# A change to a kernel

A Trainium2 kernel in raw Bass. Each change is traced through the code before it is run; then its result is given, and at the end why.

## The inputs

From the reference program:

~~~python
kernel_name = 'mk_adaln_attn_ffn_d1_seqx_r8_23c13e'
~~~

The reference program's inputs, by name, type and shape:

~~~text
x: float32 [32, 32, 256]
cond_2048: float32 [32, 256]
L0_cond_ada_w: float32 [256, 1536]
L0_cond_ada_b: float32 [1536]
L0_cond_qkv_w: float32 [256, 6144]
L0_cond_qkv_b: float32 [6144]
L0_cond_out_w: float32 [2048, 256]
L0_cond_out_b: float32 [256]
L0_cond_ffn_w1: float32 [256, 1024]
L0_cond_ffn_b1: float32 [1024]
L0_cond_ffn_w2: float32 [1024, 256]
L0_cond_ffn_b2: float32 [256]
L0_attn_Wz: float32 [256, 256]
L0_attn_bz: float32 [256]
L0_attn_Wn: float32 [256, 256]
L0_attn_bn: float32 [256]
L0_cond2_coupling: float32 [256, 256]
L0_cond2_bias: float32 [256]
L0_ffn_Wr: float32 [16, 256]
L0_ffn_br: float32 [16]
L0_ffn_W1: float32 [1024, 256]
L0_ffn_W2: float32 [256, 1024]
~~~

## The kernel

This version passes the check below. Parts that the changes do not touch are left out, as marked.

~~~python
from contextlib import ExitStack
import concourse.bass as bass
from concourse import mybir
ALU = mybir.AluOpType
ACT = mybir.ActivationFunctionType
F32 = mybir.dt.float32
F16 = mybir.dt.float16
BF16 = mybir.dt.bfloat16
AX_X = mybir.AxisListType.X
P = 128
B, T, D = 32, 32, 256
N = B * T
KB = D // P
H, DH = 16, 128
QUAD = 4
NQUAD = H // QUAD
HALF = N // 2
NH = N // HALF
G = N // P
NB4 = P // T
MLP = 4 * D
MB = MLP // P
NBLK, TOPK = 16, 4
LN_EPS = 1e-6
# ... lines 25 to 47 left out
SHIFT1, SCALE1, GATE1, SHIFT2, SCALE2, GATE2 = range(6)
NBANK = 5
# ... lines 50 to 52 left out
USE_OUT = [[28, 29, 32, 37], [33, 34, 38, 39]]
USES_PER_PASS = 40
CSCALE = 64.0
# ... lines 56 to 62 stand in the diff
        def sem(name):
            return ctx.enter_context(nc.semaphore(name))
        bank = [ctx.enter_context(nc.psum_tensor(f"bank{i}", [P, 512], F32)) for i in range(NBANK)]
        score = ctx.enter_context(nc.psum_tensor("score", [P, 2, 512], F32))
        spare = ctx.enter_context(nc.psum_tensor("spare", [P, 512], F32))
        x_sb = sb("x_sb", [P, KB, N])
        cond_sb = sb("cond_sb", [P, KB, B])
# ... lines 70 to 72 left out
        wqk_sb = sb("wqk_sb", [P, QUAD, KB, 2, DH])
        wv_sb = sb("wv_sb", [P, KB, QUAD * DH])
        wo_sb = sb("wo_sb", [P, QUAD, D])
# ... lines 76 to 80 left out
        coup_rest = sb("coup_rest", [P, KB, D])
# ... lines 82 to 85 left out
        ones = sb("ones", [P, P])
        ident = sb("ident", [P, P], BF16)
        ident32 = sb("ident32", [P, P])
        ada = sb("ada", [P, 6, KB, B])
# ... lines 90 to 96 stand in the diff
        x1 = sb("x1", [P, KB, N])
        big = sb("big", [P, 2 * 4096])
# ... lines 99 to 107 stand in the diff
        tok_rstd = sb("tok_rstd", [P, G])
        tok_tmp = sb("tok_tmp", [P, G])
        ao_pair = ao_sb[:].rearrange("p j n -> p (j n)").bitcast(F16).rearrange("p (j c n) -> p j c n", j=QUAD, c=2)
        x1_pair = x1[:].rearrange("p k n -> p (k n)").bitcast(F16).rearrange("p (c k n) -> p c k n", c=2, k=KB)
# ... lines 112 to 114 left out
        wo_pair = pairs_sb[:, 4096:6144].rearrange("p (c j n) -> p c j n", c=2, j=QUAD)
# ... lines 116 to 119 left out
        sc = sb("sc", [P, G, T])
        pe_ = sb("pe_", [P, G, T])
        pn = sb("pn", [P, G, T])
# ... lines 123 to 130 stand in the diff
        tz = sb("tz", [P, HALF])
        tz_of = (tz[:], var[:, 0])
# ... lines 133 to 138 stand in the diff
        zb = square[:, 1]
        f1_pair = wqk_sb[:].rearrange("p j k w d -> p (j k w d)").bitcast(F16).rearrange("p (c n) -> p c n", c=2)
        f2_parts = (wv_sb[:].rearrange("p k n -> p (k n)").bitcast(F16), wo_sb[:].rearrange("p j n -> p (j n)").bitcast(F16))
        w1_pair = f2_sb[:].rearrange("p m n -> p (m n)").bitcast(F16).rearrange("p (c n) -> p c n", c=2)
        w2_pair = f1_sb[:].rearrange("p k n -> p (k n)").bitcast(F16).rearrange("p (c n) -> p c n", c=2)
        h_half = big[:, 0:MB * P].rearrange("p (a n) -> p a n", a=2)
# ... lines 145 to 153 stand in the diff
        qs = sb("qs", [P, 3, KB, B])
        ps = sb("ps", [P, KB * B])
# ... lines 156 to 161 left out
        sq = sb("sq", [P, KB * B])
# ... lines 163 to 175 left out
        def v_(name, j=None):
            a, b = VEC[name]
            return vec[:, a:b] if j is None else vec[:, a + j:a + j + 1]
# ... lines 179 to 181 left out
        ada2_summed = sem("ada2_summed")
        ada1_read = sem("ada1_read")
        ada2_ready = sem("ada2_ready")
        ident32_ready = sem("ident32_ready")
        tok_var_ready = sem("tok_var_ready")
        tok_std_ready = sem("tok_std_ready")
# ... lines 188 to 191 left out
        qk_loaded = [sem(f"qk_loaded{j}") for j in range(QUAD)]
        v_loaded = sem("v_loaded")
        o_loaded = sem("o_loaded")
# ... lines 195 to 205 stand in the diff
        act_step = sem("act_step")
        full = [sem(f"full{i}") for i in range(NBANK)]
        free = [sem(f"free{i}") for i in range(NBANK)]
# ... lines 209 to 216 left out
        high_placed = sem("high_placed")
        ptx_ready = sem("ptx_ready")
# ... lines 219 to 228 stand in the diff
        hid_high_ready = sem("hid_high_ready")
        hid_low_ready = sem("hid_low_ready")
        coup_ready = sem("coup_ready")
        x3_ready = sem("x3_ready")
# ... lines 233 to 256 left out
        coupled = sem("coupled")
        p_ready = sem("p_ready")
# ... lines 259 to 267 stand in the diff
        FILL = {0: W2[24:30], 1: [("logits", 0)], 2: [("logits", 1)], 3: W2[30:38], 4: HID[0:8], 5: HID[8:16],
                6: HID[16:24], 7: MASK[0:4] + W2[38:42], 8: W2[42:48] + HID[24:27], 9: HID[27:35], 10: HID[35:43],
# ... lines 270 to 272 left out
        def bank_of(use):
            return use % NBANK
        def count_of(use, start=0):
            return start * (USES_PER_PASS // NBANK) + use // NBANK + 1
        NPAR = USES_PER_PASS // NBANK
        NSPLIT = len(SPLIT_ORDER)
# ... lines 279 to 285 left out
        def mlp_arrays(t):
# ... lines 287 to 290 left out
            hi, lo = ((f1_pair[:, 0], f1_pair[:, 1]), f2_parts, (w2_pair[:, 0], w2_pair[:, 1]),
                      (w1_pair[:, 0], w1_pair[:, 1]))[f]
            return w, hi[:, s], lo[:, s]
        class Own:
            def __init__(self, eng, semaphore):
                self.eng, self.sem, self.n, self.base = eng, semaphore, 0, 0
            def step(self, ins):
                ins.then_inc(self.sem, 1)
# ... lines 299 to 306 stand in the diff
        def _(sp):
            for n in range(G // 2):
                sp.dma_start(x_tok[:, 2 * n:2 * n + 2], xtok[:, 2 * n:2 * n + 2]).then_inc(x_loaded[n], 16)
            sp.dma_start(wqk_sb[:, 0], wqk[0]).then_inc(qk_loaded[0], 16)
            sp.dma_start(wv_sb[:], wv[0]).then_inc(v_loaded, 16)
            sp.dma_start(adaw_sb[:, :, 2 * D:], ada_w[:, :, 2 * D:]).then_inc(ada2_loaded, 16)
# ... lines 313 to 336 stand in the diff
            sp.wait_ge(stored, 16 * G)
        @block.gpsimd
        def _(pool):
# ... lines 340 to 343 left out
            own.wait()
# ... lines 345 to 355 left out
            def mlp_split_low(t):
                w, high_part, low_part = mlp_arrays(t)
                pool.wait_ge(mlp_high_ready, t + 1)
                nc.gpsimd.tensor_scalar(w, w, WSCALE, None, ALU.mult).then_inc(mlp_scaled, 1)
                pool.wait_ge(mlp_scaled, t + 1)
                nc.gpsimd.tensor_tensor(low_part, w, high_part, ALU.subtract).then_inc(mlp_split, 1)
            for i in range(NQUAD):
# ... lines 363 to 370 stand in the diff
                        s = slice(q * T, (q + 1) * T)
                        pool.wait_ge(high_placed, i * (QUAD * NB4) + NB4 * j + q + 1)
                        nc.gpsimd.tensor_tensor(ptx[s, 1, :, s], pt[s], ptx[s, 0, :, s], ALU.subtract
                                                ).then_inc(ptx_ready, 1)
                for t in range(NSPLIT):
                    split(t)
                    if t == 3:
                        pool.wait_ge(split_ready, i * NSPLIT + t + 1)
                        place_low(0)
                        pool.wait_ge(ptx_ready, i * (QUAD * NB4) + NB4)
                pool.wait_ge(split_ready, i * NSPLIT + NSPLIT)
                for j in range(1, QUAD):
# ... lines 383 to 389 stand in the diff
                pool.wait_ge(ptx_ready, i * (QUAD * NB4) + QUAD * NB4)
            pool.wait_ge(x1_ready, 2 * NH)
# ... lines 392 to 395 left out
        def _(act):
            own = Own(act, act_step)
# ... lines 398 to 416 stand in the diff
                    s = slice(h * HALF, (h + 1) * HALF)
                    act.wait_ge(normed, n * KB + k + 1)
                    nc.scalar.activation(x1_pair[:, 0, k, s], drive[:, k, s], ACT.Copy).then_inc(x1_high_ready, 1)
            def weights_high(i, t):
                w, pair = split_arrays(*SPLIT_ORDER[t])
                kind, part = SPLIT_ORDER[t]
# ... lines 423 to 525 left out
            def empty(use, dst, func, bias=0.0, scale=1.0):
# ... lines 527 to 545 stand in the diff
                        act.wait_ge(hid_low_ready, n - 1)
                    use = USE_F1[h] + m
                    empty(use, gelu_of[n % 2], ACT.Gelu, bias=v_("ffn_b1", m), scale=1.0 / WSCALE)
                    act.wait_ge(free[bank_of(use)], count_of(use) + 1)
# ... lines 550 to 628 left out
        def _(pe):
            def mm(dst, lhsT, rhs, start, stop, **kw):
                return nc.tensor.matmul(dst, lhsT, rhs, start=start, stop=stop, **kw)
            def parts3(dst, a, b):
                return sum3(dst, ((a, b),))
            def sum3(dst, operands, start=True, stop=True):
                for n, (a, b) in enumerate(operands):
                    mm(dst, a[:, 0], b[:, 0], start and n == 0, False)
# ... lines 637 to 652 stand in the diff
                        last = mm(dst[:, (c - first) * B:(c - first + 1) * B], adaw_sb[:, k, c * P:(c + 1) * P], cond_sb[:, k],
                                  k == 0, k == KB - 1)
                return last
            pe.wait_ge(small_loaded, 48)
            ada_chunks(spare, 0, 2 * KB).then_inc(ada_summed, 1)
            pe.wait_ge(ident32_ready, 1)
            for g in range(G):
                pe.wait_ge(tok_normed, g + 1)
                for k in range(KB):
                    last = nc.tensor.transpose(bank[g // 4 * KB + k][:, g % 4 * P:(g % 4 + 1) * P],
                                               x_norm[:, g, k * P:(k + 1) * P], ident32[:])
                    if g % 4 == 3:
# ... lines 665 to 671 stand in the diff
                    return bank[bank_of(use)]
                def taken(use):
                    pe.wait_ge(free[bank_of(use)], i * NPAR + count_of(use) + 1)
                def project(j):
                    pe.wait_ge(split_ready, i * NSPLIT + SPLIT_ORDER.index(("qk", j)) + 1)
                    weights = wqk_pair[:, j % 2].rearrange("p c (k w d) -> p c k w d", k=KB, w=2)
                    for h in range(NH):
                        pe.wait_ge(x1_ready, h + 1)
# ... lines 680 to 701 left out
                def mix(j):
# ... lines 703 to 705 left out
                    pe.wait_ge(ptx_ready, i * (QUAD * NB4) + NB4 * (j + 1))
                    for h in range(NH):
# ... lines 708 to 711 left out
                                          ptx[:, :, g])
# ... lines 713 to 719 stand in the diff
                            taken(USE_PV[j])
                            taken(USE_PV[j] + 1)
# ... lines 722 to 729 stand in the diff
                values(0, 1)
# ... lines 731 to 753 left out
            def fill(use):
                pe.wait_ge(free[bank_of(use)], count_of(use))
                return bank[bank_of(use)]
            def product(use, weights, rhs, nk):
                dst = fill(use)
# ... lines 759 to 771 stand in the diff
                if h == 0:
                    pe.wait_ge(mlp_split, 4)
                weights = f1_pair.rearrange("p c (k n) -> p c k n", k=KB)
                for m in range(MB):
                    dst = fill(USE_F1[h] + m)
                    sum3(dst[:], [(weights[:, :, k, m * P:(m + 1) * P], x1_pair[:, :, k, h * HALF:(h + 1) * HALF])
                                  for k in range(KB)]).then_inc(full[bank_of(USE_F1[h] + m)], 1)
            def output_layer(h):
# ... lines 780 to 785 left out
                for m, ob in order:
                    pe.wait_ge(hid_low_ready, h * MB + m + 1)
                    s = slice(m * D + ob * P, m * D + (ob + 1) * P)
                    hi, lo = (hid_pair[:, m, c, h * HALF:(h + 1) * HALF] for c in range(2))
# ... lines 790 to 792 left out
                    if m == MB - 1:
                        last.then_inc(full[bank_of(USE_F2[h] + ob)], 1)
            def gates(h):
                pe.wait_ge(x3_ready, (h + 1) * KB)
# ... lines 797 to 804 stand in the diff
            output_layer(1)
# ... lines 806 to 811 left out
            def drop(m):
                last = mm(bank[m // 4][:, m % 4 * P:(m % 4 + 1) * P], dropx[:, m * P:(m + 1) * P], ident[:], False, True,
                          skip_group_check=True)
                if m % 4 == 3:
                    last.then_inc(hidden_full, 1)
            def second_layer(part):
                m, ob, c = part // 6, part % 6 // 3, part % 3
                at = m * D + ob * P
# ... lines 820 to 888 left out
        def _(dve):
            own = Own(dve, dve_step)
            V = nc.vector
            V.memset(sq[:, 0:1], 0.0).then_inc(free[NBANK - 1], 1)
            V.memset(eps[:], LN_EPS).then_inc(eps_ready, 1)
            own.step(V.memset(lg[:, NBLK:], BIG))
            def mod(c, k, h):
                nb = HALF // T
# ... lines 897 to 940 stand in the diff
            for g in range(G):
                if g == 0:
                    own.wait()
# ... lines 944 to 964 left out
            def add_ada(src, first, last):
                return V.tensor_tensor(
                    ada[:, first:last].rearrange("p a k b -> p (a k) b"),
                    src[:, first * KB * B:last * KB * B].rearrange("p (a b) -> p a b", b=B),
                    v_("ada_b")[:, first * KB:last * KB].unsqueeze(2).broadcast_to([P, (last - first) * KB, B]), ALU.add)
# ... lines 970 to 973 left out
            for h in range(NH):
# ... lines 975 to 979 left out
                for k in range(KB):
                    dve.wait_ge(free[h * KB + k], 1)
                    V.tensor_tensor(tok(drive[:, k, s]), tok(drive[:, k, s]), mod(SHIFT1, k, h), ALU.add
                                    ).then_inc(normed, 1)
                for k in range(KB):
                    dve.wait_ge(x1_high_ready, h * KB + k + 1)
                    last = V.tensor_tensor(x1_pair[:, 1, k, s], drive[:, k, s], x1_pair[:, 0, k, s], ALU.subtract)
                    if k < KB - 1:
                        own.step(last)
# ... lines 989 to 999 stand in the diff
            for i in range(NQUAD):
                own.n, own.base = 0, i * STEPS + start
                for w, name in enumerate(("q_b", "k_b", "v_b")):
                    V.tensor_scalar(pass_b[:, w], vec[:, i * QUAD + VEC[name][0]:(i + 1) * QUAD + VEC[name][0]], WSCALE, None,
                                    ALU.mult).then_inc(bias_ready, 1)
# ... lines 1005 to 1014 left out
                def low_proj(j, k):
                    h, w = k // 2, k % 2
                    hi, lo = (qk_sb[:, j % 2, w, c, h * HALF:(h + 1) * HALF] for c in range(2))
# ... lines 1018 to 1042 left out
                def low_pv(j):
                    for h in range(NH):
                        hi, lo = (ao_pair[:, j, c, h * HALF:(h + 1) * HALF] for c in range(2))
# ... lines 1046 to 1055 stand in the diff
                low_values(2)
                normalise(0)
# ... lines 1058 to 1071 left out
                add_heads(0, 0)
                normalise(3)
# ... lines 1074 to 1105 stand in the diff
            def wait_full(use):
                dve.wait_ge(full[bank_of(use)], count_of(use))
            def residual(h):
                s = slice(h * HALF, (h + 1) * HALF)
                for ob in range(KB):
# ... lines 1111 to 1120 stand in the diff
                    n = h * KB + ob
                    use = USE_GRU[h] + 2 * ob
                    twice, four = npos[:], zb
                    dve.wait_ge(tn_ready, n + 1)
                    dve.wait_ge(free[bank_of(use)], count_of(use) + 1)
                    own.step(V.scalar_tensor_tensor(twice, nneg_of[n % 2], 1.0, nn_of[n % 2], ALU.add, ALU.add))
                    dve.wait_ge(free[bank_of(use + 1)], count_of(use + 1) + 1)
# ... lines 1128 to 1158 left out
            own.wait()
            own.step(V.tensor_copy(coup_parts[0][:], coup_rest[:]))
            own.wait()
            own.step(V.tensor_tensor(coup_parts[1][:], coup_rest[:], coup_parts[0][:], ALU.subtract))
            own.wait()
# ... lines 1164 to 1176 stand in the diff
            min_gru(0)
            residual(1)
            V.tensor_copy(qn[:], cond_sb[:]).then_inc(q_ready, 1)
# ... lines 1180 to 1330 left out
def kernel(**inputs):
# ... lines 1332 to 1340 left out
    arrays = {
        "xtok": a["x"].reshape(G, P, D).swapaxes(0, 1),
        "xT": rows(a["x"].transpose(2, 0, 1).reshape(D, N)),
        "condT": rows(a["cond_2048"].T),
        "ada_w": rows(a["L0_cond_ada_w"]),
# ... lines 1346 to 1351 stand in the diff
        "wo": a["L0_cond_out_w"].reshape(H, DH, D).transpose(1, 0, 2),
        "ffn_w1": rows(a["L0_cond_ffn_w1"]),
# ... lines 1354 to 1359 left out
        "w2T": rows(a["L0_ffn_W2"].T),
    }
# ... lines 1362 to 1367 stand in the diff
    got = r.results[0]["out_0_dram"].reshape(P, KB, T, B)
    return np.ascontiguousarray(got.transpose(3, 2, 1, 0).reshape(B, T, D))
~~~

## The check

Each version is built for the chip and then run in the instruction-level simulator with its race detector on. The run must end, and the outputs must be finite and agree with the reference within bounds. A version can fail by a data race, a semaphore race, a deadlock, NaN or inf, wrong values, a read of memory that it has not written, or a refusal by the build. The simulator fills memory that was never written with NaN and refuses most reads of bytes that still belong to an earlier tile.

## Change 1, to the kernel above

~~~diff
--- before.py
+++ after.py
@@ -56,7 +56,7 @@
 SPLIT_ORDER = [("qk", 0), ("v", 0), ("v", 1), ("qk", 1), ("qk", 2), ("o", 0), ("o", 1), ("qk", 3)]
 WSCALE = 16.0
 DROP = -2.0 ** 24
-def build(nc, xtok, xT, condT, ada_w, vecs, br, wqk, wv, wo, ffn_w1, ffn_w2, wzT, wnT, coupT, wrT, w1T, w2T, out):
+def build(nc, xtok, xT, condT, ada_w, vecs, gate_b, out_b, gate_rows, br, wqk, wv, wo, ffn_w1, ffn_w2, wzT, wnT, coupT, wrT, w1T, w2T, out):
     with ExitStack() as ctx:
         def sb(name, shape, dt=F32):
             return ctx.enter_context(nc.sbuf_tensor(name, shape, dt))
@@ -90,7 +90,6 @@
         centred = sb("centred", [P, KB, HALF])
         square = sb("square", [P, KB, HALF])
         var = sb("var", [P, NH, HALF])
-        newton = coup_rest[:].rearrange("p k n -> p (k n)")
         rstd = sb("rstd", [P, NH, HALF])
         eps = sb("eps", [P, 1])
         eps_log = sb("eps_log", [P, 1])
@@ -99,9 +98,19 @@
         qk_sb = big[:, 0:4096].bitcast(F16).rearrange("p (r w c n) -> p r w c n", r=2, w=2, c=2)
         v_sb = big[:, 4096:8192].bitcast(F16).rearrange("p (g c n) -> p g c n", g=G, c=2)
         adaw_sb = big[:, 4096:4096 + KB * 6 * D].rearrange("p (k n) -> p k n", k=KB)
+        drive = sb("drive", [P, KB, N])
+        drive_flat = drive[:].rearrange("p k n -> p (k n)")
         ao_sb = sb("ao_sb", [P, QUAD, N])
         x_tok = ao_sb[:, 0:2].rearrange("p j (g n) -> p (j g) n", n=D)
         x_norm = ao_sb[:, 2:4].rearrange("p j (g n) -> p (j g) n", n=D)
+        x2_norm = ao_sb[:, 0:2].rearrange("p j (g n) -> p (j g) n", n=D)
+        x3 = ao_sb[:, 2:4]
+        gate_tok = drive_flat.rearrange("p (g n) -> p g n", n=D)
+        gate_row = rstd[0:B, 0, 0:D]
+        gate_bias = rstd[0:B, 0, D:2 * D]
+        out_bias = rstd[:, 1, 0:D]
+        xtok_of = (centred[:].rearrange("p k (g n) -> p (k g) n", n=D), square[:].rearrange("p k (g n) -> p (k g) n", n=D))
+        tok_shift = sb("tok_shift", [P, G])
         tok_stats = sb("tok_stats", [P, G, 6])
         tok_mv = sb("tok_mv", [P, G, 2])
         tok_std = sb("tok_std", [P, G])
@@ -123,8 +132,9 @@
         pt = sb("pt", [P, G, T])
         sraw = sb("sraw", [P, G, T])
         ptx = sb("ptx", [P, 2, G, P], F16)
-        acc = sb("acc", [P, KB, N])
+        acc = sb("acc", [P, G, D])
         hb = sb("hb", [P, KB])
+        b2_scaled = sb("b2_scaled", [P, KB])
         bn_neg = sb("bn_neg", [P, KB])
         bn_twice = sb("bn_twice", [P, KB])
         nn_ = sb("nn_", [P, HALF])
@@ -133,6 +143,7 @@
         nn_of = (nn_[:], var[:, 1])
         wscale = tz
         tn = sb("tn", [P, HALF])
+        heads_of = (nn_[:], tn[:])
         nneg_of = (tn[:], square[:, 0])
         npos = sb("npos", [P, HALF])
         za = sb("za", [P, HALF])
@@ -145,9 +156,6 @@
         h_pair = big[:, MB * P:2 * MB * P].bitcast(F16).rearrange("p (c m n) -> p c m n", c=2, m=MB)
         hid_pair = big[:, :].bitcast(F16).rearrange("p (m c n) -> p m c n", m=MB, c=2)
         gelu_of = (npos[:], za[:])
-        centred_of = ((centred[:, 0], centred[:, 1]), (nn_[:], tn[:]))
-        square_of = ((square[:, 0], square[:, 1]), (npos[:], za[:]))
-        drive = sb("drive", [P, KB, N])
         drive_pair = sb("drive_pair", [P, 2, T, KB * B], F16)
         c2_shifted = sb("c2_shifted", [P, KB])
         scaled_eye = sb("scaled_eye", [P, P], F16)
@@ -195,11 +203,6 @@
         ones_ready = sem("ones_ready")
         ident_ready = sem("ident_ready")
         ada_summed = sem("ada_summed")
-        mean_ready = sem("mean_ready")
-        var_ready = sem("var_ready")
-        centred_ready = sem("centred_ready")
-        square_ready = sem("square_ready")
-        rstd_ready = sem("rstd_ready")
         x1_ready = sem("x1_ready")
         dve_step = sem("dve_step")
         pool_step = sem("pool_step")
@@ -219,10 +222,23 @@
         eps_ready = sem("eps_ready")
         normed = sem("normed")
         x1_high_ready = sem("x1_high_ready")
-        scaled_ready = sem("scaled_ready")
         w_high_ready = sem("w_high_ready")
         split_ready = sem("split_ready")
+        pool_scaled = sem("pool_scaled")
         x2_ready = sem("x2_ready")
+        x2_taken = sem("x2_taken")
+        xtok_loaded = sem("xtok_loaded")
+        bias_rows_loaded = sem("bias_rows_loaded")
+        gate_row_ready = sem("gate_row_ready")
+        gate_row_stored = sem("gate_row_stored")
+        gate_loaded = sem("gate_loaded")
+        heads_gated = sem("heads_gated")
+        ln_step = sem("ln_step")
+        tok_scale_ready = sem("tok_scale_ready")
+        x2_normed = sem("x2_normed")
+        x2_turned = sem("x2_turned")
+        turned_read = sem("turned_read")
+        residual_step = sem("residual_step")
         mlp_scaled = sem("mlp_scaled")
         mlp_high_ready = sem("mlp_high_ready")
         mlp_split = sem("mlp_split")
@@ -259,9 +275,10 @@
         out_ready = sem("out_ready")
         stored = sem("stored")
         AFTER = NQUAD * USES_PER_PASS
-        USE_F1 = [AFTER, AFTER + MB + KB]
-        USE_GRU = [AFTER + 2 * MB + KB, AFTER + 2 * (MB + KB) + 2 * KB]
-        USE_F2 = [AFTER + MB, AFTER + 2 * MB + KB + 2 * KB]
+        USE_X2 = [AFTER, AFTER + KB + MB]
+        USE_F1 = [AFTER + KB, AFTER + 3 * KB + MB]
+        USE_F2 = [AFTER + 2 * KB + MB, AFTER + 5 * KB + 2 * MB]
+        USE_GRU = [AFTER + 3 * KB + 2 * MB, AFTER + 6 * KB + 2 * MB]
         HID = [("hidden", part) for part in range(6 * MB)]
         MASK = [("mask", m) for m in range(MB)]
         W2 = [("out", part) for part in range(6 * MB)]
@@ -299,8 +316,6 @@
                 self.n += 1
             def wait(self):
                 self.eng.wait_ge(self.sem, self.base + self.n)
-        def var_bank(n):
-            return spare[:] if n % NH == 0 else score[:, 0]
         s8 = score[:].rearrange("p a (g s) -> p (a g) s", g=4)
         block = ctx.enter_context(nc.Block())
         @block.sync
@@ -313,24 +328,33 @@
             for j in range(1, QUAD):
                 sp.dma_start(wqk_sb[:, j], wqk[j]).then_inc(qk_loaded[j], 16)
             sp.dma_start(wo_sb[:], wo[:, 0:QUAD]).then_inc(o_loaded, 16)
+            for part in range(2):
+                sp.dma_start(xtok_of[part], xtok[:, part * G // 2:(part + 1) * G // 2]).then_inc(xtok_loaded, 16)
+            sp.dma_start(gate_bias, gate_b).then_inc(bias_rows_loaded, 16)
+            sp.dma_start(out_bias, out_b).then_inc(bias_rows_loaded, 16)
             sp.dma_start(x_sb[:], xT).then_inc(xT_loaded, 16)
             for dst, src in ((br_sb, br), (f1_sb, ffn_w1), (f2_sb, ffn_w2), (wz_sb, wzT), (wn_sb, wnT),
                              (coup_sb, coupT), (wr_sb, wrT), (w1_sb, w1T), (w2_sb, w2T)):
                 sp.dma_start(dst[:], src).then_inc(late_loaded, 16)
-            with sp.Fori(0, NQUAD - 1) as i:
+            for i in range(NQUAD - 1):
                 for t, (kind, part) in enumerate(SPLIT_ORDER):
                     if (kind, part) in (("v", 0), ("o", 0)):
                         continue
                     sp.wait_ge(split_ready, i * NSPLIT + t + 1)
                     if kind == "qk":
-                        sp.dma_start(wqk_sb[:, part],
-                                     wqk[bass.ds(i * QUAD + QUAD + part, 1)].rearrange("a p k w d -> (a p) k w d")
-                                     ).then_inc(qk_loaded[part], 16)
+                        sp.dma_start(wqk_sb[:, part], wqk[(i + 1) * QUAD + part]).then_inc(qk_loaded[part], 16)
                     elif kind == "v":
-                        sp.dma_start(wv_sb[:], wv[bass.ds(i + 1, 1)].rearrange("a p k n -> (a p) k n")
-                                     ).then_inc(v_loaded, 16)
+                        sp.dma_start(wv_sb[:], wv[i + 1]).then_inc(v_loaded, 16)
                     else:
-                        sp.dma_start(wo_sb[:], wo[:, bass.ds(i * QUAD + QUAD, QUAD)]).then_inc(o_loaded, 16)
+                        sp.dma_start(wo_sb[:], wo[:, (i + 1) * QUAD:(i + 2) * QUAD]).then_inc(o_loaded, 16)
+                if i == 0:
+                    sp.wait_ge(gate_row_ready, 1)
+                    sp.dma_start(gate_rows, gate_row).then_inc(gate_row_stored, 16)
+                    sp.wait_ge(gate_row_stored, 16)
+                    for b in range(NB4):
+                        sp.dma_start(gate_tok[b * T:(b + 1) * T],
+                                     gate_rows.rearrange("(g b) d -> b g d", b=NB4)[b].unsqueeze(0).broadcast_to([T, G, D])
+                                     ).then_inc(gate_loaded, 16)
             for g in range(G):
                 sp.wait_ge(out_ready, KB * (g + 1))
                 sp.dma_start(out[:, :, g * P:(g + 1) * P], osb[:, :, g * P:(g + 1) * P]).then_inc(stored, 16)
@@ -363,8 +387,8 @@
                 def split(t):
                     w, pair = split_arrays(*SPLIT_ORDER[t])
                     pool.wait_ge(w_high_ready, i * NSPLIT + t + 1)
-                    nc.gpsimd.tensor_scalar(w, w, WSCALE, None, ALU.mult).then_inc(scaled_ready, 1)
-                    pool.wait_ge(scaled_ready, i * NSPLIT + t + 1)
+                    nc.gpsimd.tensor_scalar(w, w, WSCALE, None, ALU.mult).then_inc(pool_scaled, 1)
+                    pool.wait_ge(pool_scaled, i * NSPLIT + t + 1)
                     nc.gpsimd.tensor_tensor(pair[:, 1], w, pair[:, 0], ALU.subtract).then_inc(split_ready, 1)
                 def place_low(j):
                     for q in range(NB4):
@@ -383,7 +407,7 @@
                     place_low(j)
                     if i == NQUAD - 1:
                         pool.wait_ge(ptx_ready, i * (QUAD * NB4) + NB4 * (j + 1))
-                        parts = ((0, 1), (2, 3), (4, 5, 6, 7))[j - 1]
+                        parts = ((0, 1), (2,), (3, 4, 5, 6, 7))[j - 1]
                         for t in parts:
                             mlp_split_low(t)
                         pool.wait_ge(mlp_split, parts[-1] + 1)
@@ -398,19 +422,6 @@
             act.dma_start(cond_sb[:], condT).then_inc(small_loaded, 16)
             act.dma_start(adaw_sb[:, :, 0:2 * D], ada_w[:, :, 0:2 * D]).then_inc(small_loaded, 16)
             act.dma_start(vec[:], vecs).then_inc(small_loaded, 16)
-            def squares(n):
-                for k in range(KB):
-                    act.wait_ge(centred_ready, n * KB + k + 1)
-                    nc.scalar.activation(square_of[n % NH][k], centred_of[n % NH][k], ACT.Square).then_inc(square_ready, 1)
-            def log_table():
-                nc.scalar.activation(eps_log[:], eps[:], ACT.Ln)
-            def logs(n):
-                h = n % NH
-                act.wait_ge(var_ready, n + 1)
-                own.step(nc.scalar.activation(rstd[:, h], var_bank(n), ACT.Ln, bias=eps[:]))
-                own.step(nc.scalar.activation(var[:, h], var_bank(n), ACT.Identity, bias=eps[:]))
-            def roots(n):
-                nc.scalar.activation(rstd[:, n % NH], rstd[:, n % NH], ACT.Exp, scale=-0.5).then_inc(rstd_ready, 1)
             def x1_high(n):
                 h = n % NH
                 for k in range(KB):
@@ -527,19 +538,36 @@
                 act.wait_ge(full[bank_of(use)], count_of(use))
                 nc.scalar.activation(dst, bank[bank_of(use)][:], func, bias=bias, scale=scale
                                      ).then_inc(free[bank_of(use)], 1)
-            log_table()
-            for h in range(NH):
-                squares(h)
-            for h in range(NH):
-                logs(h)
-                own.wait()
-                roots(h)
+            nc.scalar.activation(eps_log[:], eps[:], ACT.Sqrt)
+            def root_x2(h):
+                gs = slice(h * G // 2, (h + 1) * G // 2)
+                act.wait_ge(tok_var_ready, 1 + (h + 1) * G // 2)
+                nc.scalar.activation(tok_std[:, gs], tok_mv[:, gs, 1], ACT.Sqrt, bias=eps[:]).then_inc(tok_std_ready, 1)
+            def normalise_x2(h):
+                act.wait_ge(tok_scale_ready, h + 1)
+                for g in range(h * G // 2, (h + 1) * G // 2):
+                    nc.scalar.activation(x2_norm[:, g], acc[:, g], ACT.Identity, bias=tok_shift[:, g:g + 1],
+                                         scale=tok_rstd[:, g:g + 1]).then_inc(x2_normed, 1)
+            def empty_x2(h):
+                for k in range(KB):
+                    use = USE_X2[h] + k
+                    act.wait_ge(full[bank_of(use)], count_of(use))
+                    nc.scalar.activation(x3[:, k, h * HALF:(h + 1) * HALF], bank[bank_of(use)][:], ACT.Copy
+                                         ).then_inc(x2_taken, 1)
+            root_x2(0)
+            normalise_x2(0)
+            empty_x2(0)
             x1_high(NH)
+            root_x2(1)
+            nc.scalar.activation(eps_log[:], eps[:], ACT.Gelu)
             for h in range(NH):
                 for m in range(MB):
                     n = h * MB + m
                     if n == 2:
+                        normalise_x2(1)
+                    if n == MB:
                         x1_high(NH + 1)
+                        empty_x2(1)
                     if n == MB:
                         mlp_highs(8, 16)
                     if n >= 2:
@@ -637,16 +665,6 @@
                     mm(dst, a[:, 0], b[:, 1], False, False)
                     last = mm(dst, a[:, 1], b[:, 0], False, stop and n == len(operands) - 1)
                 return last
-            def mean_of(src, n):
-                h = n % NH
-                for k in range(KB):
-                    last = mm(score[:, h], ones[:], src[:, k, h * HALF:(h + 1) * HALF], k == 0, k == KB - 1)
-                last.then_inc(mean_ready, 1)
-            def var_of(n):
-                for k in range(KB):
-                    pe.wait_ge(square_ready, n * KB + k + 1)
-                    last = mm(var_bank(n), ones[:], square_of[n % NH][k], k == 0, k == KB - 1)
-                last.then_inc(var_ready, 1)
             def ada_chunks(dst, first, last_chunk):
                 for c in range(first, last_chunk):
                     for k in range(KB):
@@ -665,7 +683,9 @@
                         last.then_inc(turned, 1)
             pe.wait_ge(ada2_loaded, 16)
             pe.wait_ge(ada1_read, 1)
-            ada_chunks(spare[:, 2 * KB * B:], 2 * KB, 6 * KB).then_inc(ada2_summed, 1)
+            for k in range(KB):
+                mm(spare[0:B, 0:D], cond_sb[:, k], adaw_sb[:, k, 2 * D:3 * D], k == 0, k == KB - 1)
+            ada_chunks(spare[:, D:], 3 * KB, 6 * KB).then_inc(ada2_summed, 1)
             with pe.Fori(0, NQUAD) as i:
                 def fill(use):
                     pe.wait_ge(free[bank_of(use)], i * NPAR + count_of(use))
@@ -713,7 +733,6 @@
                         last.then_inc(full[bank_of(use)], 1)
                 def out_project(pair, c, js):
                     use = USE_OUT[pair][c]
-                    h, ob = c // KB, c % KB
                     first, end = js[0] == 2 * pair, js[-1] == 2 * pair + 1
                     if c == 0:
                         for j in js:
@@ -722,8 +741,13 @@
                         if (pair, first) == (0, True):
                             pe.wait_ge(split_ready, i * NSPLIT + SPLIT_ORDER.index(("o", 1)) + 1)
                     dst = fill(use) if first else bank[bank_of(use)]
-                    last = sum3(dst[:], [(wo_pair[:, :, j, ob * P:(ob + 1) * P], ao_pair[:, j, :, h * HALF:(h + 1) * HALF])
-                                         for j in js], first, end)
+                    for g in (2 * c, 2 * c + 1):
+                        for n, j in enumerate(js):
+                            at, begin = dst[:, g % 2 * D:(g % 2 + 1) * D], first and n == 0 and g % 2 == 0
+                            hi, lo = (ao_pair[:, j, part, g * P:(g + 1) * P] for part in range(2))
+                            mm(at, hi, wo_pair[:, 0, j], begin, False, skip_group_check=True)
+                            mm(at, hi, wo_pair[:, 1, j], False, False, skip_group_check=True)
+                            last = mm(at, lo, wo_pair[:, 0, j], False, end and n == len(js) - 1, skip_group_check=True)
                     if end:
                         last.then_inc(full[bank_of(use)], 1)
                 project(0)
@@ -759,13 +783,24 @@
                 for k in range(nk):
                     last = mm(dst[:], weights(k), rhs(k), k == 0, k == nk - 1)
                 last.then_inc(full[bank_of(use)], 1)
-            for h in range(NH):
-                pe.wait_ge(x2_ready, KB * (h + 1))
-                if h == 0:
-                    pe.wait_ge(ones_ready, 1)
-                mean_of(acc, h)
-            for h in range(NH):
-                var_of(h)
+            def turn_x2(h):
+                for k in range(KB):
+                    dst = fill(USE_X2[h] + k)
+                    for g in range(h * G // 2, (h + 1) * G // 2):
+                        pe.wait_ge(x2_ready, g + 1)
+                        last = nc.tensor.transpose(dst[:, g % 4 * P:(g % 4 + 1) * P], acc[:, g, k * P:(k + 1) * P], ident32[:])
+                    last.then_inc(full[bank_of(USE_X2[h] + k)], 1)
+            def turn_normed(h):
+                if h:
+                    pe.wait_ge(turned_read, KB * h)
+                for g in range(h * G // 2, (h + 1) * G // 2):
+                    pe.wait_ge(x2_normed, g + 1)
+                    for k in range(KB):
+                        last = nc.tensor.transpose(score[:, k, g % 4 * P:(g % 4 + 1) * P], x2_norm[:, g, k * P:(k + 1) * P],
+                                                   ident32[:])
+                last.then_inc(x2_turned, 1)
+            turn_x2(0)
+            turn_normed(0)
             pe.wait_ge(late_loaded, 9 * 16)
             def hidden_layer(h):
                 pe.wait_ge(x1_ready, NH + h + 1)
@@ -797,8 +832,10 @@
                 for ob in range(KB):
                     for w, weights in enumerate((wn_sb, wz_sb)):
                         product(USE_GRU[h] + 2 * ob + w, lambda k: weights[:, k, ob * P:(ob + 1) * P],
-                                lambda k: acc[:, k, h * HALF:(h + 1) * HALF], KB)
+                                lambda k: x3[:, k, h * HALF:(h + 1) * HALF], KB)
             hidden_layer(0)
+            turn_normed(1)
+            turn_x2(1)
             output_layer(0)
             hidden_layer(1)
             gates(0)
@@ -897,44 +934,6 @@
                 return ada[:, c, k, h * nb:(h + 1) * nb].unsqueeze(2).broadcast_to([P, nb, T])
             def tok(ap):
                 return ap.rearrange("p (b t) -> p b t", t=T)
-            def centre(src, n):
-                h = n % NH
-                dve.wait_ge(mean_ready, n + 1)
-                for k in range(KB):
-                    V.tensor_tensor(centred_of[h][k], src[:, k, h * HALF:(h + 1) * HALF], score[:, h], ALU.subtract
-                                    ).then_inc(centred_ready, 1)
-            def normalised(n, dst):
-                h = n % NH
-                s = slice(h * HALF, (h + 1) * HALF)
-                dve.wait_ge(rstd_ready, n + 1)
-                own.step(V.tensor_tensor(newton, rstd[:, h], rstd[:, h], ALU.mult))
-                own.wait()
-                own.step(V.scalar_tensor_tensor(newton, newton, -0.5, var[:, h], ALU.mult, ALU.mult))
-                own.wait()
-                own.step(V.scalar_tensor_tensor(rstd[:, h], newton, 1.5, rstd[:, h], ALU.add, ALU.mult))
-                own.wait()
-                for k in range(KB):
-                    own.step(V.tensor_tensor(dst[:, k, s], centred_of[h][k], rstd[:, h], ALU.mult))
-            def modulate(n, shift, scale, dst, apart=False):
-                h = n % NH
-                s = slice(h * HALF, (h + 1) * HALF)
-                own.wait()
-                for k in range(KB):
-                    own.step(V.tensor_tensor(tok(dst[:, k, s]), tok(dst[:, k, s]), mod(scale, k, h), ALU.mult))
-                own.wait()
-                for k in range(KB):
-                    last = V.tensor_tensor(tok(dst[:, k, s]), tok(dst[:, k, s]), mod(shift, k, h), ALU.add)
-                    if apart:
-                        last.then_inc(normed, 1)
-                    elif k < KB - 1:
-                        own.step(last)
-                if apart:
-                    for k in range(KB):
-                        dve.wait_ge(x1_high_ready, n * KB + k + 1)
-                        last = V.tensor_tensor(x1_pair[:, 1, k, s], dst[:, k, s], x1_pair[:, 0, k, s], ALU.subtract)
-                        if k < KB - 1:
-                            own.step(last)
-                last.then_inc(x1_ready, 1)
             for g in range(G):
                 dve.wait_ge(x_loaded[g // 2], 16)
                 own.step(V.bn_stats(tok_stats[:, g], x_tok[:, g]))
@@ -989,11 +988,80 @@
                 last.then_inc(x1_ready, 1)
             def late_start():
                 dve.wait_ge(ada2_summed, 1)
-                add_ada(spare, GATE1, GATE2 + 1).then_inc(ada2_ready, 1)
+                dve.wait_ge(bias_rows_loaded, 32)
+                V.tensor_tensor(gate_row, spare[0:B, 0:D], gate_bias, ALU.add).then_inc(ada2_ready, 1)
+                add_ada(spare[:, D - 3 * KB * B:], SHIFT2, GATE2 + 1).then_inc(ada2_ready, 1)
+                V.tensor_scalar(acc[:], out_bias.unsqueeze(1).broadcast_to([P, G, D]), WSCALE ** 2, None, ALU.mult
+                                ).then_inc(ada2_ready, 1)
+                dve.wait_ge(ada2_ready, 3)
+                V.tensor_scalar(gate_row, gate_row, WSCALE ** -2, None, ALU.mult).then_inc(gate_row_ready, 1)
+                V.tensor_scalar(ada[:, SCALE2], ada[:, SCALE2], 1.0, None, ALU.add).then_inc(ada2_ready, 1)
+                V.tensor_scalar(ada[:, GATE2], ada[:, GATE2], 1.0 / WSCALE, None, ALU.mult).then_inc(ada2_ready, 1)
+                V.tensor_scalar(b2_scaled[:], v_("ffn_b2"), WSCALE, None, ALU.mult).then_inc(ada2_ready, 1)
+            ln = Own(dve, ln_step)
+            def pair_of(c):
+                return acc[:, 2 * c:2 * c + 2].rearrange("p g n -> p (g n)")
+            def gate_of(c):
+                return gate_tok[:, 2 * c:2 * c + 2].rearrange("p g n -> p (g n)")
+            def close_heads(c):
+                use = USE_OUT[0][c]
+                if c == 0:
+                    dve.wait_ge(gate_loaded, 16 * NB4)
+                    dve.wait_ge(xtok_loaded, 32)
+                dve.wait_ge(free[bank_of(use)], (NQUAD - 1) * NPAR + count_of(use) + 1)
+                ln.step(V.tensor_tensor(pair_of(c), pair_of(c), gate_of(c), ALU.mult))
+                ln.wait()
+                ln.step(V.tensor_tensor(pair_of(c), pair_of(c),
+                                        xtok_of[c // 2][:, c % 2 * 2:c % 2 * 2 + 2].rearrange("p g n -> p (g n)"), ALU.add))
+            def last_heads(c):
+                use = USE_OUT[1][c]
+                dve.wait_ge(full[bank_of(use)], (NQUAD - 1) * NPAR + count_of(use))
+                if c >= 2:
+                    ln.wait()
+                V.tensor_tensor(heads_of[c % 2], bank[bank_of(use)][:], gate_of(c), ALU.mult).then_inc(free[bank_of(use)], 1)
+                dve.wait_ge(free[bank_of(use)], (NQUAD - 1) * NPAR + count_of(use) + 1)
+                ln.wait()
+                V.tensor_tensor(pair_of(c), pair_of(c), heads_of[c % 2], ALU.add).then_inc(x2_ready, 2)
+                dve.wait_ge(x2_ready, 2 * c + 2)
+                for g in (2 * c, 2 * c + 1):
+                    ln.step(V.bn_stats(tok_stats[:, g], acc[:, g]))
+            def token_var(h):
+                ln.wait()
+                for g in range(h * G // 2, (h + 1) * G // 2):
+                    V.bn_aggr(tok_mv[:, g], tok_stats[:, g]).then_inc(tok_var_ready, 1)
+            def token_scale(h):
+                gs = slice(h * G // 2, (h + 1) * G // 2)
+                dve.wait_ge(tok_std_ready, h + 2)
+                ln.step(V.reciprocal(tok_rstd[:, gs], tok_std[:, gs]))
+                ln.wait()
+                ln.step(V.tensor_tensor(tok_tmp[:, gs], tok_rstd[:, gs], tok_rstd[:, gs], ALU.mult))
+                ln.wait()
+                ln.step(V.scalar_tensor_tensor(tok_tmp[:, gs], tok_mv[:, gs, 1], LN_EPS, tok_tmp[:, gs], ALU.add, ALU.mult))
+                ln.wait()
+                ln.step(V.tensor_scalar(tok_tmp[:, gs], tok_tmp[:, gs], -0.5, 1.5, ALU.mult, ALU.add))
+                ln.wait()
+                ln.step(V.tensor_tensor(tok_rstd[:, gs], tok_tmp[:, gs], tok_rstd[:, gs], ALU.mult))
+                ln.wait()
+                V.scalar_tensor_tensor(tok_shift[:, gs], tok_mv[:, gs, 0], -1.0, tok_rstd[:, gs], ALU.mult, ALU.mult
+                                       ).then_inc(tok_scale_ready, 1)
+            def modulate(h):
+                s = slice(h * HALF, (h + 1) * HALF)
+                dve.wait_ge(x2_turned, h + 1)
                 for k in range(KB):
-                    V.tensor_copy(acc[:, k], v_("out_b", k).broadcast_to([P, N])).then_inc(ada2_ready, 1)
-                dve.wait_ge(ada2_ready, 1 + KB)
-                V.tensor_scalar(ada[:, SCALE2], ada[:, SCALE2], 1.0, None, ALU.add).then_inc(ada2_ready, 1)
+                    V.tensor_tensor(tok(drive[:, k, s]), tok(score[:, k]), mod(SCALE2, k, h), ALU.mult
+                                    ).then_inc(turned_read, 1)
+                for k in range(KB):
+                    dve.wait_ge(turned_read, h * KB + k + 1)
+                    V.tensor_tensor(tok(drive[:, k, s]), tok(drive[:, k, s]), mod(SHIFT2, k, h), ALU.add
+                                    ).then_inc(normed, 1)
+            def x1_low(h):
+                s = slice(h * HALF, (h + 1) * HALF)
+                for k in range(KB):
+                    dve.wait_ge(x1_high_ready, (NH + h) * KB + k + 1)
+                    last = V.tensor_tensor(x1_pair[:, 1, k, s], drive[:, k, s], x1_pair[:, 0, k, s], ALU.subtract)
+                    if k < KB - 1:
+                        ln.step(last)
+                last.then_inc(x1_ready, 1)
             STEPS = QUAD * 4
             PAIRS = 4 * QUAD + G + NH * QUAD
             start = own.n
@@ -1046,10 +1114,9 @@
                         low(USE_PV[j] + h, hi, lo, pass_b[:, 2, j:j + 1])
                 def add_heads(pair, c):
                     use = USE_OUT[pair][c]
-                    a = acc[:, c % KB, c // KB * HALF:(c // KB + 1) * HALF]
+                    a = pair_of(c)
                     dve.wait_ge(full[bank_of(use)], i * NPAR + count_of(use))
-                    V.scalar_tensor_tensor(a, bank[bank_of(use)][:], WSCALE ** -2, a, ALU.mult, ALU.add
-                                           ).then_inc(free[bank_of(use)], 1)
+                    V.tensor_tensor(a, bank[bank_of(use)][:], a, ALU.add).then_inc(free[bank_of(use)], 1)
                 low_projs(0)
                 low_values(0, 1)
                 shift(0)
@@ -1074,32 +1141,38 @@
                 add_heads(0, 1)
                 low_pv(2)
                 add_heads(0, 2)
-                low_pv(3)
-                add_heads(0, 3)
-                for c in range(KB * NH):
-                    add_heads(1, c)
+                if i < NQUAD - 1:
+                    low_pv(3)
+                    add_heads(0, 3)
+                    for c in range(KB * NH):
+                        add_heads(1, c)
+                else:
+                    for c in range(3):
+                        close_heads(c)
+                    low_pv(3)
+                    last_heads(0)
+                    last_heads(1)
+                    token_var(0)
+                    add_heads(0, 3)
+                    token_scale(0)
+                    close_heads(3)
+                    last_heads(2)
                 assert own.n == STEPS and pairs[0] == PAIRS
             own.n, own.base = start + NQUAD * STEPS, 0
-            for use in range(AFTER - NBANK, AFTER):
-                dve.wait_ge(free[bank_of(use)], count_of(use) + 1)
+            dve.wait_ge(ada2_ready, 6)
+            modulate(0)
+            x1_low(0)
+            last_heads(3)
+            token_var(1)
             dve.wait_ge(xT_loaded, 16)
-            dve.wait_ge(ada2_ready, 2 + KB)
-            for h in range(NH):
-                s = slice(h * HALF, (h + 1) * HALF)
-                for ob in range(KB):
-                    own.step(V.tensor_tensor(tok(acc[:, ob, s]), tok(acc[:, ob, s]), mod(GATE1, ob, h), ALU.mult))
-                own.wait()
-                for ob in range(KB):
-                    V.tensor_tensor(acc[:, ob, s], acc[:, ob, s], x_sb[:, ob, s], ALU.add).then_inc(x2_ready, 1)
-            dve.wait_ge(x2_ready, KB * NH)
-            for h in range(NH):
-                centre(acc, h)
-            for h in range(NH):
-                normalised(h, drive)
-                modulate(NH + h, SHIFT2, SCALE2, drive, True)
+            token_scale(1)
             def hidden_lows(h):
                 for m in range(MB):
                     n = h * MB + m
+                    if n == MB - 1:
+                        modulate(1)
+                    if n == MB:
+                        x1_low(1)
                     hi, lo = (hid_pair[:, m, c, h * HALF:(h + 1) * HALF] for c in range(2))
                     dve.wait_ge(hid_high_ready, n + 1)
                     V.tensor_tensor(lo, gelu_of[n % 2], hi, ALU.subtract).then_inc(hid_low_ready, 1)
@@ -1111,10 +1184,11 @@
                     use = USE_F2[h] + ob
                     wait_full(use)
                     tmp = centred[:, ob]
-                    V.scalar_tensor_tensor(tok(tmp), tok(bank[bank_of(use)][:]), 1.0 / WSCALE, mod(GATE2, ob, h),
-                                           ALU.mult, ALU.mult).then_inc(free[bank_of(use)], 1)
+                    dve.wait_ge(x2_taken, h * KB + ob + 1)
+                    V.scalar_tensor_tensor(tok(tmp), tok(bank[bank_of(use)][:]), b2_scaled[:, ob:ob + 1], mod(GATE2, ob, h),
+                                           ALU.add, ALU.mult).then_inc(free[bank_of(use)], 1)
                     dve.wait_ge(free[bank_of(use)], count_of(use) + 1)
-                    V.tensor_tensor(acc[:, ob, s], acc[:, ob, s], tmp, ALU.add).then_inc(x3_ready, 1)
+                    V.tensor_tensor(x3[:, ob, s], x3[:, ob, s], tmp, ALU.add).then_inc(x3_ready, 1)
             def min_gru(h):
                 s = slice(h * HALF, (h + 1) * HALF)
                 for ob in range(KB):
@@ -1164,13 +1238,6 @@
             V.tensor_scalar(bn_neg[:], v_("bn"), -1.0, None, ALU.mult).then_inc(coup_ready, 1)
             V.tensor_scalar(bn_twice[:], v_("bn"), 2.0, None, ALU.mult).then_inc(coup_ready, 1)
             V.tensor_scalar(hb[:], v_("bz"), 0.5, None, ALU.mult).then_inc(coup_ready, 1)
-            bias2 = sq[:].rearrange("p (k b) -> p k b", k=KB)
-            own.step(V.tensor_tensor(bias2, ada[:, GATE2], v_("ffn_b2").unsqueeze(2).broadcast_to([P, KB, B]), ALU.mult))
-            own.wait()
-            for k in range(KB):
-                own.step(V.tensor_tensor(tok(acc[:, k]), tok(acc[:, k]),
-                                         bias2[:, k].unsqueeze(2).broadcast_to([P, B, T]), ALU.add))
-            own.wait()
             residual(0)
             hidden_lows(1)
             dve.wait_ge(hid_low_ready, NH * MB)
@@ -1346,6 +1413,8 @@
         "vecs": np.concatenate([column(v) for v in (
             a["L0_cond_ada_b"], *a["L0_cond_qkv_b"].reshape(3, -1), a["L0_cond_out_b"], a["L0_cond_ffn_b1"],
             a["L0_cond_ffn_b2"], a["L0_attn_bz"], a["L0_attn_bn"], a["L0_cond2_bias"])], axis=1),
+        "gate_b": np.repeat(a["L0_cond_ada_b"][None, 2 * D:3 * D], B, axis=0),
+        "out_b": np.repeat(a["L0_cond_out_b"][None], P, axis=0),
         "br": np.repeat(a["L0_ffn_br"][None], P, axis=0),
         "wqk": qkv[:, :, 0:2].transpose(3, 1, 0, 2, 4),
         "wv": qkv[:, :, 2].reshape(KB, P, NQUAD, QUAD * DH).transpose(2, 1, 0, 3),
@@ -1362,6 +1431,7 @@
     arrays = {k: np.ascontiguousarray(v) for k, v in arrays.items()}
     nc = bacc.Bacc("TRN2", target_bir_lowering=False, num_devices=1)
     args = [nc.dram_tensor(k, v.shape, mybir.dt.from_np(v.dtype), kind="ExternalInput").ap() for k, v in arrays.items()]
+    args.insert(7, nc.dram_tensor("gate_rows", (B, D), F32, kind="Internal").ap())
     out = nc.dram_tensor("out_0_dram", (P, KB, N), F32, kind="ExternalOutput").ap()
     build(nc, *args, out)
     r = run_bass_kernel_spmd(nc, [arrays], core_ids=[0])
~~~

### Trace

1. Hunks in order.
   - `build` gains `gate_b, out_b, gate_rows`.
   - `newton` goes. `drive` moves up and aliases `gate_tok`. `x2_norm` and `x3` alias `ao_sb`, bias rows alias `rstd`, `xtok_of` aliases `centred`/`square`, and `heads_of` aliases `nn_`/`tn`.
   - `acc` becomes `[P, G, D]`. `tok_shift` and `b2_scaled` are added.
   - Semaphores are swapped and `USE_*` is renumbered.
   - SP gets new loads, an unrolled pass loop and a gate round trip through DRAM.
   - Pool renames a semaphore and changes `parts`.
   - ACT, PE and DVE get a token-major second LayerNorm, a token-major `out_project`, and interleaving in the hidden layer.
   - `bias2` goes. Host arrays are added, with `args.insert(7, ...)`.

2. Host side. The arrays run xtok, xT, condT, ada_w, vecs, gate_b, out_b, so index 7 is `gate_rows`, before `br`, as in the signature. GATE1 is 2, and `2*D:3*D` is its column range. Space grows by 32 + 8 bytes before padding, which is small.

3. Ada sums. PE writes `spare[0:32, 0:256]`, then six chunks at 256..447, inside one 512-column bank. Each chunk finishes its k loop before the next start, so cleared bits cost nothing. `add_ada` starts at `D - 192 = 64` and slices 192:384, giving 256..447. These match.

4. `ada2_ready`. Three increments come before the wait for 3, covering `gate_row`, `add_ada` and the `acc` fill. Three more follow and DVE waits for 6. `bias_rows_loaded` reaches 32 from two DMAs and the wait is for all of it. Scale: `acc` holds 256·out_b plus raw banks, and the gate carries 1/256. `b2_scaled` is 16·b2 and GATE2 is over 16. The algebra agrees with the old form.

5. Gate rows. Does each partition get its own batch? Token g·128+p has batch 4g + p//32, and `"(g b) d -> b g d"` with b = p//32 selects row 4g+b. The store is waited for at 16 before the reads, and DVE waits for 64 from four loads. The DMA overwrites `drive` after `gate_row_ready`. The first LayerNorm's ACT reads of it were awaited through `x1_high_ready`, and its DVE reads come earlier in DVE's FIFO. The call of `late_start` is left out, but it has to precede the first `add_heads`, which reads `acc`.

6. `out_project`. Stationary is `ao_pair[..., g*P:]` of [128, 128] and moving is `wo_pair[:, c, j]` of [128, 256], giving token rows by 256 columns. For c = 0, g = 0 starts and clears the whole bank. g = 1 has no start, finds clear bits in columns 256..511 and overwrites, and then accumulates. The Trainium skill's page on PSUM describes exactly this. Later calls with `first` false only add. The ao wait sits under `c == 0` in both versions, so it already had to cover all columns.

7. Does `modulate(0)` destroy gates that `last_heads(3)` still needs? It writes `drive[:, k, 0:512]`, flat 0..511 and 1024..1535, which are the gates of c = 0 and c = 2. `last_heads(3)` reads flat 1536..2047. `modulate(1)` writes 512..1023 and 1536..2047, later on DVE. Closed by the layout.

8. `ao_sb` reuse. `normalise_x2(0)` writes `ao_sb[:, 0]`, which PE reads for pair 0. `tok_scale_ready` comes after `add_heads(0, 3)`, which waited for use 37, the last pair-0 projection. `x3` covers heads 2 and 3. `empty_x2(0)` waits for `full` of use 160, a PE transpose after every projection, and PE matmuls complete in order.

9. Use numbers. X2[0] 160,161; F1[0] 162..169; X2[1] 170,171; F2[0] 172,173; F1[1] 174..181; GRU[0] 182..185; F2[1] 186,187; GRU[1] 188..191. The PE order is turn, hidden, turn, output, hidden, gates, output, gates, which is the same sequence.

10. Last-pass banks. Use 38 (bank 3) needs 33 emptied by `last_heads(0)`, and 39 (bank 4) needs 34. DVE takes 33, 34, 37, 38, then 39 after `modulate(0)`. F1 use 164 (bank 4) needs 39 free. `last_heads(3)` does not depend on hidden work, so there is no cycle.

11. DVE read-after-write. `close_heads(0)` waits for `free[3]` ≥ 24+6+1 = 31, the completion of `add_heads(0,0)`. Three closes make `ln.n` 6, and `last_heads(0)` waits for it before adding. `x2_ready` goes 2, 4, 6, 8 and `bn_stats` waits `2c+2`. `token_scale` waits between each dependent pair.

12. Is the increment of 2 on a compute instruction legal? The Trainium skill's overview says compute semaphores increment by 1. No printed line shows a builder check of it, so it stays a small build risk. The count itself is sound, as PE waits `g + 1` and either pair member is complete at the increment.

13. Hidden-loop cycle test.
    - ACT at n = 2 needs `tok_scale_ready` 2, which DVE gives before `hidden_lows(0)` if that call lies in the left-out lines after `token_scale(1)`. `token_scale(1)` needs `tok_std_ready` 3, issued by ACT before the loop.
    - DVE at n = 7 runs `modulate(1)` and needs `x2_turned` 2. PE reaches it after use 169, which needs 164 (m = 2) freed. ACT at n = 7 needs `hid_low_ready` 6, already given.
    - ACT at n = 8 needs `normed` 7, 8 from `modulate(1)` and lows 7. PE output needs lows 8. DVE then runs `residual(0)`, then `x1_low(1)`, which gives `x1_ready` 4 to PE. No loop.

14. Score bank. `turn_normed(1)` waits `turned_read` ≥ 2, both DVE reads of h = 0. `modulate` writes SBUF from a single PSUM operand. `x2_taken` guards `x3` at h·KB+ob+1, which reaches 4.

15. Pool. `parts` still covers 0..7 in order, and `hidden_layer` waits for 4. Pool's `x1_ready` wait of 4 is now met later. What follows it is left out, and no printed DVE step before `x1_low(1)` visibly depends on it. The removed `ones_ready` wait went with `mean_of` and `var_of`, the printed users of `ones`.

16. Weighing. The riskiest new access is `modulate(0)` writing over live gates, closed by the half-row layout of step 7 and by `last_heads(2)` preceding it. The residual risks are the increment of 2 and the left-out consumers of `acc`, `ones` and Pool's late work. No certain fault was found, so a pass is forecast.

Verdict before the run: it passes the check (chance of passing: 77 in 100).

### Result

The version deadlocked.

~~~text
DeadlockException: Deadlock detected!
simulate(): machine quiescent with 54 timeline(s) still parked — deadlock:
  core 0 I-1084: parked on SemWait { wait: SyncWait { sync_type: semaphore, id: 129, ant_name: Some("full0"), wait_mode: sem_ge_imm, wait_value: Some(34), wait_reg: None }, receive_overhead_ns: 8 }
  core 0 I-121: parked on SemWait { wait: SyncWait { sync_type: semaphore, id: 202, ant_name: Some("out_ready"), wait_mode: sem_ge_imm, wait_value: Some(2), wait_reg: None }, receive_overhead_ns: 0 }
  core 0 I-2023: parked on SemWait { wait: SyncWait { sync_type: semaphore, id: 134, ant_name: Some("free0"), wait_mode: sem_ge_imm, wait_value: Some(34), wait_reg: None }, receive_overhead_ns: 29 }
[cut]
~~~

## Why change 1 failed

Another version passed the same check. Against the failing version:

~~~diff
--- before.py
+++ after.py
@@ -226,7 +226,6 @@
         split_ready = sem("split_ready")
         pool_scaled = sem("pool_scaled")
         x2_ready = sem("x2_ready")
-        x2_taken = sem("x2_taken")
         xtok_loaded = sem("xtok_loaded")
         bias_rows_loaded = sem("bias_rows_loaded")
         gate_row_ready = sem("gate_row_ready")
@@ -553,7 +552,7 @@
                     use = USE_X2[h] + k
                     act.wait_ge(full[bank_of(use)], count_of(use))
                     nc.scalar.activation(x3[:, k, h * HALF:(h + 1) * HALF], bank[bank_of(use)][:], ACT.Copy
-                                         ).then_inc(x2_taken, 1)
+                                         ).then_inc(free[bank_of(use)], 1)
             root_x2(0)
             normalise_x2(0)
             empty_x2(0)
@@ -1171,11 +1170,11 @@
                     n = h * MB + m
                     if n == MB - 1:
                         modulate(1)
-                    if n == MB:
-                        x1_low(1)
                     hi, lo = (hid_pair[:, m, c, h * HALF:(h + 1) * HALF] for c in range(2))
                     dve.wait_ge(hid_high_ready, n + 1)
                     V.tensor_tensor(lo, gelu_of[n % 2], hi, ALU.subtract).then_inc(hid_low_ready, 1)
+                if h == 0:
+                    x1_low(1)
             def wait_full(use):
                 dve.wait_ge(full[bank_of(use)], count_of(use))
             def residual(h):
@@ -1184,7 +1183,7 @@
                     use = USE_F2[h] + ob
                     wait_full(use)
                     tmp = centred[:, ob]
-                    dve.wait_ge(x2_taken, h * KB + ob + 1)
+                    dve.wait_ge(free[bank_of(USE_X2[h] + ob)], count_of(USE_X2[h] + ob) + 1)
                     V.scalar_tensor_tensor(tok(tmp), tok(bank[bank_of(use)][:]), b2_scaled[:, ob:ob + 1], mod(GATE2, ob, h),
                                            ALU.add, ALU.mult).then_inc(free[bank_of(use)], 1)
                     dve.wait_ge(free[bank_of(use)], count_of(use) + 1)
~~~

`fill(use)` waits `free[bank_of(use)] >= count_of(use)`, so every earlier use of a bank must have incremented `free` once.

`turn_x2(0)` fills uses 160 and 161 (banks 0 and 1). The printed code empties use 160 only in `empty_x2`, whose copy ends in `.then_inc(x2_taken, 1)`. So `free0` stays at 33, the value that admitted use 160.

`hidden_layer(0)` takes uses 162, 163 and 164 on banks 2 to 4. At m = 3 it reaches use 165: bank 0, `count_of` = 165 // 5 + 1 = 34. PE parks on `free0` >= 34. ACT, emptying that same use, parks on `full0` >= 34. SP parks on `out_ready` >= 2, downstream of both. These are the three parked waits that the message names.

The deciding rule is the kernel's own counting protocol, confirmed by the message.

The repair makes the copy increment `free[bank_of(use)]`, which cures the fault. `x2_taken` is dropped, and `residual` now waits for `count_of(USE_X2[h] + ob) + 1` on the bank, which is 34 for use 160. The passing version also runs `x1_low(1)` at the end of `hidden_lows(0)` instead of at n = 8. The printed lines do not show whether that move is needed, but the parked waits belong to m = 3, before either place.

A chip would hang too: the increment is in no instruction, and the Trainium skill's page on debugging hangs lists unsatisfiable semaphore waits as a cause. Not run on one.

The trace in hindsight. Step 9 stopped short. Its numbers and its order ("X2[0] 160,161; F1[0] 162..169") are right, but it compared only the order of uses; it never checked that each use gives its bank back. Running `fill(165)` by hand (bank 0, needs 34) and asking who increments `free0` after use 160 would have led to `.then_inc(x2_taken, 1)`.

Step 14 named that semaphore, "`x2_taken` guards `x3`", without noting that it stood in the place of the `free` increment. Step 13's "No loop" tested uses 169 and 164 on bank 4 and skipped bank 0. No cycle was needed: an increment was simply missing. Step 10 looked only at uses on banks 2 to 4. Step 16's "No certain fault" fell with these.

Step 12's doubt about the increment of 2 stands in the passing version, which still has `.then_inc(x2_ready, 2)`. The build and simulator accept it, while the Trainium skill's overview says compute semaphores increment by 1. Its behaviour on a chip is not run.

To carry over. When a change adds uses to a rotating set of banks counted by full and free semaphores, check for each new use that its reader increments that bank's `free`, and run the next fill of the same bank by number.
